# A change to a kernel

A Trainium2 kernel in Tile for eight cores. Each change is traced through the code before it is run; then its result is given, and at the end why.

## The inputs

From the reference program:

~~~python
kernel_name = 'mk_perceiver_d1_seqx_r4_c0166e'
~~~

The reference program's inputs, by name, type and shape, before any split over the cores:

~~~text
x: bfloat16 [8, 64, 256]
ctx_768: bfloat16 [8, 1601, 192]
L0_xattn_Wq: bfloat16 [256, 1024]
L0_xattn_Wk: bfloat16 [192, 1024]
L0_xattn_Wv: bfloat16 [192, 1024]
L0_xattn_Wo: bfloat16 [1024, 256]
L0_xattn_bo: bfloat16 [256]
L0_attn_norm_w: bfloat16 [256]
L0_attn_x_proj_w: bfloat16 [144, 256]
L0_attn_dt_proj_w: bfloat16 [256, 16]
L0_attn_dt_proj_b: bfloat16 [256]
L0_attn_A_log: bfloat16 [256, 64]
L0_attn_D: bfloat16 [256]
L0_attn_out_proj_w: bfloat16 [256, 256]
L0_ffn_weight: bfloat16 [256, 256]
L0_ffn_bias: bfloat16 [256]
~~~

## The kernel

This version passes the check below. Lines that stand in the diff are not repeated here, as marked.

~~~python
from concourse import mybir
BF = mybir.dt.bfloat16
F = mybir.dt.float32
I32 = mybir.dt.int32
# ... lines 5 to 13 stand in the diff
def kernel(tc, ins, outs):
    nc = tc.nc
    V, S, G, T = nc.vector, nc.scalar, nc.gpsimd, nc.tensor
# ... lines 17 to 179 stand in the diff
        V.tensor_scalar(sc[:], am[:], 1.0 / 7.5, 1e-30, op0=OP.mult, op1=OP.max)
        rc = tl([p, nb], F, "rc" + tag)
        V.reciprocal(rc[:], sc[:])
        v = tl([p, nb, 32], F, "v" + tag)
        V.tensor_tensor(v[:], src, rc[:].unsqueeze(2).to_broadcast([p, nb, 32]), op=OP.mult)
        m = tl([p, nb, 32], F, "m" + tag)
        V.tensor_scalar(m[:].bitcast(I32), v[:].bitcast(I32), 0x7F800000, None, op0=OP.bitwise_and)
        V.tensor_scalar(m[:], m[:], 1.0, 1.5 * 2.0 ** 20, op0=OP.max, op1=OP.mult)
# ... lines 188 to 389 stand in the diff
        cc.remote_dma_broadcast_einops(every[:], mine[:], remote_sem=recv, repeat="R p f -> S p R f")
        cc.wait_inc(recv, 16, acquire=[every[:]])
    nc.sync.dma_start(out=out[:, :, :].rearrange("b q d -> q b d"), in_=every[:])
    sb_cm.__exit__(None, None, None)
~~~

## The check

Each version is built for the chip and then run in the instruction-level simulator with its race detector on. The run must end, and the outputs must be finite and agree with the reference within bounds. A version can fail by a data race, a semaphore race, a deadlock, NaN or inf, wrong values, a read of memory that it has not written, or a refusal by the build. The simulator fills memory that was never written with NaN and refuses most reads of bytes that still belong to an earlier tile. Tile gives a tile its slot at its first write; tiles of one tag take their slots in the order in which the code first writes them, while other ready work may be reordered; a deadlock over slots is found when the kernel is built.

## Change 1, to the kernel above

~~~diff
--- before.py
+++ after.py
@@ -5,9 +5,11 @@
 ACT = mybir.ActivationFunctionType
 OP = mybir.AluOpType
 AX = mybir.AxisListType
-N_KEY = 1601
 KT = 13
-LAST = N_KEY - 12 * 128
+LAST = 1601 - 12 * 128
+NQ = 32
+PW = 416
+C0 = 16
 def input_shard_spec():
     b = ("core_a", "core_b", "hbm")
     return {"x": (b, None, None), "ctx_768": (b, None, None)}
@@ -17,163 +19,181 @@
     out = outs[0]
     sb_cm = tc.sbuf_pool(name="sb", bufs=1)
     sb = sb_cm.__enter__()
+    ps_cm = tc.psum_pool(name="ps", bufs=1)
+    ps = ps_cm.__enter__()
+    tiles = {}
     def tl(shape, dt, name):
-        return sb.tile(shape, dt, name=name)
+        if name not in tiles:
+            tiles[name] = sb.tile(shape, dt, name=name)
+        return tiles[name]
+    def pt(shape, dt, name, tag="gen", bufs=4):
+        return ps.tile(shape, dt, name=name, tag=tag, bufs=bufs)
     S.preload_act_table_set("natural_log_exp_and_others")
     x_in = tl([64, 256], BF, "x_in")
-    ctx = tl([128, KT, 200], BF, "ctx")
+    ctx = tl([128, 6, PW], BF, "ctx")
+    ctxl = tl([LAST, 200], BF, "ctxl")
     wq = tl([128, 2, 1024], BF, "wq")
-    wkA = tl([128, 1024], BF, "wkA")
-    wkB = tl([64, 1024], BF, "wkB")
-    wvA = tl([128, 1024], BF, "wvA")
-    wvB = tl([128, 1024], BF, "wvB")
+    wk = tl([96, 2, 1024], BF, "wk")
+    wv = tl([96, 2, 1024], BF, "wv")
     wo = tl([128, 8, 256], BF, "wo")
     bo = tl([1, 256], BF, "bo")
     nw = tl([128, 2], BF, "nw")
-    xpw0 = tl([128, 256], BF, "xpw0")
-    xpw1 = tl([16, 256], BF, "xpw1")
+    xpd = tl([16, 256], BF, "xpd")
+    xbc = tl([128, 256], BF, "xbc")
     dtw = tl([128, 2, 16], BF, "dtw")
-    dtb = tl([128, 2], BF, "dtb")
+    dtb = tl([1, 256], BF, "dtb")
     alog = tl([128, 2, 64], BF, "alog")
     dD = tl([128, 2], BF, "dD")
     opw = tl([128, 2, 256], BF, "opw")
     fw = tl([128, 2, 256], BF, "fw")
     fb = tl([1, 256], BF, "fb")
-    nc.sync.dma_start(out=x_in[:], in_=ins["x"][0, :, :])
+    def row(nm):
+        return ins[nm][:].rearrange("(o d) -> o d", o=1)
     cx = ins["ctx_768"]
-    nc.scalar.dma_start(out=wkA[:], in_=ins["L0_xattn_Wk"][0:128, :])
-    nc.scalar.dma_start(out=wkB[:], in_=ins["L0_xattn_Wk"][128:192, :])
-    nc.sync.dma_start(out=wq[:], in_=ins["L0_xattn_Wq"][:, :].rearrange("(k p) f -> p k f", p=128))
-    main = cx[0, 0:1536, :].rearrange("(p t) c -> p t c", p=128)
-    nc.sync.dma_start(out=ctx[:, 0:6, 0:192], in_=main[:, 0:6, :])
-    nc.scalar.dma_start(out=ctx[:, 6:12, 0:192], in_=main[:, 6:12, :])
-    nc.sync.dma_start(out=ctx[0:LAST, 12, 0:192], in_=cx[0, 1536:1601, :])
-    G.dma_start(out=alog[:], in_=ins["L0_attn_A_log"][:, :].rearrange("(k p) n -> p k n", p=128))
-    G.dma_start(out=xpw0[:], in_=ins["L0_attn_x_proj_w"][0:128, :])
-    G.dma_start(out=xpw1[:], in_=ins["L0_attn_x_proj_w"][128:144, :])
-    G.dma_start(out=dtw[:], in_=ins["L0_attn_dt_proj_w"][:, :].rearrange("(k p) r -> p k r", p=128))
-    G.dma_start(out=opw[:], in_=ins["L0_attn_out_proj_w"][:, :].rearrange("(k p) d -> p k d", p=128))
-    G.dma_start(out=fw[:], in_=ins["L0_ffn_weight"][:, :].rearrange("(k p) d -> p k d", p=128))
-    for t, nm in ((nw, "L0_attn_norm_w"), (dtb, "L0_attn_dt_proj_b"), (dD, "L0_attn_D")):
-        with nc.allow_non_contiguous_dma(reason="small vectors"):
-            G.dma_start(out=t[:], in_=ins[nm][:].rearrange("(k p) -> p k", p=128))
-    G.dma_start(out=bo[:], in_=ins["L0_xattn_bo"][:].rearrange("(o d) -> o d", o=1))
-    G.dma_start(out=fb[:], in_=ins["L0_ffn_bias"][:].rearrange("(o d) -> o d", o=1))
-    nc.sync.dma_start(out=wvA[:], in_=ins["L0_xattn_Wv"][0:128, :])
-    nc.sync.dma_start(out=wvB[0:64, :], in_=ins["L0_xattn_Wv"][128:192, :])
-    nc.sync.dma_start(out=wo[:], in_=ins["L0_xattn_Wo"][:, :].rearrange("(k p) d -> p k d", p=128))
+    main = cx[0, 0:1536, :].rearrange("(p t) c -> p (t c)", p=128)
+    D = nc.sync.dma_start
+    D(out=x_in[:], in_=ins["x"][0, :, :])
+    D(out=wk[:], in_=ins["L0_xattn_Wk"][:, :].rearrange("(k p) f -> p k f", p=96))
+    D(out=wq[:], in_=ins["L0_xattn_Wq"][:, :].rearrange("(k p) f -> p k f", p=128))
+    for i in range(2):
+        D(out=ctx[:, 3 * i:3 * i + 3, C0:C0 + 384],
+          in_=main[:, 1152 * i:1152 * i + 1152].rearrange("p (t c) -> p t c", c=384))
+    D(out=ctxl[:, 1:193], in_=cx[0, 1536:1601, :])
+    D(out=xpd[:], in_=ins["L0_attn_x_proj_w"][0:16, :])
+    D(out=xbc[:], in_=ins["L0_attn_x_proj_w"][16:144, :])
+    D(out=dtw[:], in_=ins["L0_attn_dt_proj_w"][:, :].rearrange("(k p) r -> p k r", p=128))
+    D(out=opw[:], in_=ins["L0_attn_out_proj_w"][:, :].rearrange("(k p) d -> p k d", p=128))
+    with nc.allow_non_contiguous_dma(reason="small vectors"):
+        D(out=nw[:], in_=ins["L0_attn_norm_w"][:].rearrange("(k p) -> p k", p=128))
+        D(out=dD[:], in_=ins["L0_attn_D"][:].rearrange("(k p) -> p k", p=128))
+    D(out=wv[:], in_=ins["L0_xattn_Wv"][:, :].rearrange("(k p) f -> p k f", p=96))
+    D(out=wo[:], in_=ins["L0_xattn_Wo"][:, :].rearrange("(k p) d -> p k d", p=128))
+    D(out=bo[:], in_=row("L0_xattn_bo"))
+    D(out=dtb[:], in_=row("L0_attn_dt_proj_b"))
+    D(out=alog[:], in_=ins["L0_attn_A_log"][:, :].rearrange("(k p) n -> p k n", p=128))
+    D(out=fw[:], in_=ins["L0_ffn_weight"][:, :].rearrange("(k p) d -> p k d", p=128))
+    D(out=fb[:], in_=row("L0_ffn_bias"))
+    eps = tl([64, 3], F, "eps")
+    G.memset(eps[:, 0:1], 1e-5)
+    G.memset(eps[:, 1:2], 1e-11)
     idf = tl([128, 128], F, "idf")
     G.memset(idf[:], 0.0)
     G.affine_select(out=idf[:], in_=idf[:], compare_op=OP.not_equal, fill=1.0, base=0,
                     pattern=[[-1, 128]], channel_multiplier=1)
     idb = tl([128, 128], BF, "idb")
     G.tensor_copy(idb[:], idf[:])
+    G.memset(ctx[:, :, C0 - 1:C0], 1.0)
+    G.memset(ctx[:, :, C0 + 384:C0 + 385], 1.0)
+    G.memset(ctxl[:, 0:1], 1.0)
     ones1 = tl([1, 64], BF, "ones1")
     G.memset(ones1[:], 1.0)
-    G.memset(ctx[:, :, 192:193], 1.0)
-    G.memset(wvB[64:128, :], 0.0)
-    ctxTA = tl([128, KT, 128], BF, "ctxTA")
-    ctxTB = tl([128, KT, 128], BF, "ctxTB")
-    G.memset(ctxTB[64:128], 0.0)
-    qtA = tl([128, 1024], BF, "qtA")
-    qtB = tl([128, 1024], BF, "qtB")
-    G.memset(qtB[64:128, :], 0.0)
-    utA = tl([128, 1024], BF, "utA")
-    utB = tl([128, 1024], BF, "utB")
-    G.memset(utB[64:128, :], 0.0)
-    def ln_stats(src, tag):
-        st = tl([64, 6], F, "st" + tag)
-        V.bn_stats(st[:], src)
-        mv = tl([64, 2], F, "mv" + tag)
-        V.bn_aggr(mv[:], st[:])
-        return mv
-    epsln = tl([64, 1], F, "epsln")
-    G.memset(epsln[:], 1e-5)
-    epsrms = tl([64, 1], F, "epsrms")
-    G.memset(epsrms[:], 1e-6)
-    def rsqrt(src, eps, tag):
-        r = tl([64, 1], F, "rs" + tag)
-        S.activation(r[:], src, ACT.Ln, bias=eps[:])
-        S.activation(r[:], r[:], ACT.Exp, scale=-0.5)
-        return r
-    ps1_cm = tc.psum_pool(name="ps1", bufs=1, reuse_waits="tile")
-    ps1 = ps1_cm.__enter__()
-    mv = ln_stats(x_in[:], "1")
-    rstd = rsqrt(mv[:, 1:2], epsln, "1")
+    onec = tl([128, 1], F, "onec")
+    G.memset(onec[:], 1.0)
+    def ctx_rows(kt, n, aug):
+        if kt == 12:
+            return ctxl[0:n, 0:193] if aug else ctxl[0:n, 1:193]
+        o = C0 + 192 * (kt % 2)
+        if not aug:
+            return ctx[0:n, kt // 2, o:o + 192]
+        return ctx[0:n, kt // 2, o - 1:o + 192] if kt % 2 == 0 else ctx[0:n, kt // 2, o:o + 193]
+    def rows_of(kt):
+        return 128 if kt < 12 else LAST
+    st1 = tl([64, 6], F, "st1")
+    V.bn_stats(st1[:], x_in[:])
+    mv1 = tl([64, 2], F, "mv1")
+    V.bn_aggr(mv1[:], st1[:])
+    rs1 = tl([64, 1], F, "rs1")
+    S.activation(rs1[:], mv1[:, 1:2], ACT.Ln, bias=eps[:, 0:1])
+    S.activation(rs1[:], rs1[:], ACT.Exp, scale=-0.5)
     xn1 = tl([64, 256], BF, "xn1")
-    V.tensor_scalar(xn1[:], x_in[:], mv[:, 0:1], rstd[:], op0=OP.subtract, op1=OP.mult)
-    px = ps1.tile([128, 2, 64], BF, name="tr", bufs=2)
+    V.tensor_scalar(xn1[:], x_in[:], mv1[:, 0:1], rs1[:], op0=OP.subtract, op1=OP.mult)
+    px = pt([128, 2, 64], BF, "px")
     for k in range(2):
         T.transpose(px[:, k, :], xn1[:, k * 128:(k + 1) * 128], idb[0:64, 0:64])
     xn1T = tl([128, 2, 64], BF, "xn1T")
     V.tensor_copy(xn1T[:], px[:])
     wkT = tl([128, 8, 192], BF, "wkT")
     for g in range(2):
-        pw = ps1.tile([128, 4, 192], BF, name="tr", bufs=2)
+        pw = pt([128, 4, 192], BF, "pw")
         for i in range(4):
             hp = 4 * g + i
-            T.transpose(pw[:, i, 0:128], wkA[:, hp * 128:(hp + 1) * 128], idb[:])
-            T.transpose(pw[:, i, 128:192], wkB[:, hp * 128:(hp + 1) * 128], idb[0:64, 0:64])
-        S.activation(wkT[:, 4 * g:4 * g + 4, :], pw[:], ACT.Copy)
-    pq = ps1.tile([128, 8, 64], F, name="pq")
+            for k in range(2):
+                T.transpose(pw[:, i, k * 96:(k + 1) * 96], wk[:, k, hp * 128:(hp + 1) * 128], idb[0:96, 0:96])
+        (S.copy if g else V.tensor_copy)(wkT[:, 4 * g:4 * g + 4, :], pw[:])
+    pq = pt([128, 8, 64], F, "pq")
     for hp in range(8):
         for k in range(2):
             T.matmul(pq[:, hp, :], lhsT=wq[:, k, hp * 128:(hp + 1) * 128], rhs=xn1T[:, k, :],
                      start=(hp == 0 and k == 0), stop=(k == 1), skip_group_check=True)
     qT = tl([128, 8, 64], BF, "qT")
-    V.tensor_copy(qT[:], pq[:])
-    pqa = ps1.tile([128, 2, 8, 64], F, name="pqa")
-    pqb = ps1.tile([64, 2, 8, 64], F, name="pqb")
-    for hp in range(8):
+    V.tensor_copy(qT[:, 0:4], pq[:, 0:4])
+    V.tensor_copy(qT[:, 4:8], pq[:, 4:8])
+    qt = [tl([96, 2, 2, 8, NQ], BF, "qt%d" % i) for i in range(2)]
+    for k in range(2):
         for h2 in range(2):
+            pqt = pt([96, 8, 64], F, "pqt")
             r = slice(h2 * 64, h2 * 64 + 64)
-            T.matmul(pqa[:, h2, hp, :], lhsT=wkT[r, hp, 0:128], rhs=qT[r, hp, :],
-                     start=(hp == 0), stop=True, skip_group_check=True)
-    for hp in range(8):
-        for h2 in range(2):
-            r = slice(h2 * 64, h2 * 64 + 64)
-            T.matmul(pqb[:, h2, hp, :], lhsT=wkT[r, hp, 128:192], rhs=qT[r, hp, :],
-                     start=(hp == 0), stop=True, skip_group_check=True)
-    V.tensor_copy(qtA[:], pqa[:].rearrange("p a b q -> p (a b q)"))
-    S.activation(qtB[0:64, :], pqb[:].rearrange("p a b q -> p (a b q)"), ACT.Copy)
-    for g, (k0, k1) in enumerate(((0, 5), (5, 10), (10, 13))):
-        pt = ps1.tile([128, 5, 192], BF, name="tr", bufs=2)
+            for hp in range(8):
+                T.matmul(pqt[:, hp, :], lhsT=wkT[r, hp, k * 96:(k + 1) * 96], rhs=qT[r, hp, :],
+                         start=(hp == 0), stop=True, skip_group_check=True)
+            for i in range(2):
+                (V.tensor_copy if h2 else S.copy)(qt[i][:, k, h2], pqt[:, :, i * NQ:(i + 1) * NQ])
+    ctxT = tl([96, 2, KT * 128], BF, "ctxT")
+    for g, (k0, k1) in enumerate(((0, 4), (4, 8), (8, 12), (12, 13))):
+        pc = pt([96, 2, 4, 128], BF, "pc")
         for kt in range(k0, k1):
-            n = 128 if kt < 12 else LAST
-            T.transpose(pt[:, kt - k0, 0:n], ctx[0:n, kt, 0:128], idb[0:n, 0:n])
-        if k1 == 13:
-            V.tensor_copy(ctxTA[:, k0:12, :], pt[:, 0:2, 0:128])
-            V.tensor_copy(ctxTA[:, 12, 0:LAST], pt[:, 2, 0:LAST])
-        else:
-            V.tensor_copy(ctxTA[:, k0:k1, :], pt[:, 0:k1 - k0, 0:128])
-    for g, (k0, k1) in enumerate(((0, 7), (7, 13))):
-        pt = ps1.tile([64, 7, 128], BF, name="tr", bufs=2)
-        for kt in range(k0, k1):
-            n = 128 if kt < 12 else LAST
-            T.transpose(pt[:, kt - k0, 0:n], ctx[0:n, kt, 128:192], idb[0:n, 0:n])
-        if k1 == 13:
-            S.activation(ctxTB[0:64, k0:12, :], pt[:, 0:5, :], ACT.Copy)
-            S.activation(ctxTB[0:64, 12, 0:LAST], pt[:, 5, 0:LAST], ACT.Copy)
-        else:
-            S.activation(ctxTB[0:64, k0:k1, :], pt[:, 0:k1 - k0, :], ACT.Copy)
-    opwT = tl([128, 2, 256], BF, "opwT")
-    po = ps1.tile([128, 2, 256], BF, name="tr", bufs=2)
-    for k in range(2):
-        for o in range(2):
-            T.transpose(po[:, k, o * 128:(o + 1) * 128], opw[:, o, k * 128:(k + 1) * 128], idb[:])
-    V.tensor_copy(opwT[:], po[:])
-    xpwT = tl([128, 2, 144], BF, "xpwT")
-    pp = ps1.tile([128, 2, 144], BF, name="tr", bufs=2)
-    for k in range(2):
-        T.transpose(pp[:, k, 0:128], xpw0[:, k * 128:(k + 1) * 128], idb[:])
-        T.transpose(pp[:, k, 128:144], xpw1[:, k * 128:(k + 1) * 128], idb[0:16, 0:16])
-    V.tensor_copy(xpwT[:], pp[:])
-    dtwT = tl([16, 2, 128], BF, "dtwT")
-    pd = ps1.tile([16, 2, 128], BF, name="tr", bufs=2)
-    for k in range(2):
-        T.transpose(pd[:, k, :], dtw[:, k, :], idb[:])
-    V.tensor_copy(dtwT[:], pd[:])
-    def quantize(src, p, nb, dst, tag, eng=V):
+            n = rows_of(kt)
+            for k in range(2):
+                T.transpose(pc[:, k, kt - k0, 0:n], ctx_rows(kt, n, False)[:, k * 96:(k + 1) * 96], idb[0:n, 0:n])
+        w = (k1 - k0) * 128 if k1 < 13 else LAST
+        V.tensor_copy(ctxT[:, 0, k0 * 128:k0 * 128 + w], pc[:, 0].rearrange("p a b -> p (a b)")[:, 0:w])
+        S.copy(ctxT[:, 1, k0 * 128:k0 * 128 + w], pc[:, 1].rearrange("p a b -> p (a b)")[:, 0:w])
+    def prep_scan_weights():
+        nwf = tl([128, 2], F, "nwf")
+        G.tensor_copy(nwf[:], nw[:])
+        xbcT = tl([128, 2, 128], BF, "xbcT")
+        pp = pt([128, 2, 128], BF, "pp")
+        for k in range(2):
+            T.transpose(pp[:, k, :], xbc[:, k * 128:(k + 1) * 128], idb[:])
+        for k in range(2):
+            V.tensor_scalar(xbcT[:, k, :], pp[:, k, :], nwf[:, k:k + 1], None, op0=OP.mult)
+        dtwT = tl([16, 256], BF, "dtwT")
+        pd = pt([16, 2, 128], BF, "pd")
+        for k in range(2):
+            T.transpose(pd[:, k, :], dtw[:, k, :], idb[:])
+        V.tensor_copy(dtwT[:], pd[:].rearrange("p k d -> p (k d)"))
+        wdl = tl([128, 2, 256], BF, "wdl")
+        pl = pt([128, 2, 256], F, "pl")
+        for k in range(2):
+            T.matmul(pl[:, k, :], lhsT=xpd[:, k * 128:(k + 1) * 128], rhs=dtwT[:], start=True, stop=True,
+                     skip_group_check=True)
+        for k in range(2):
+            V.tensor_scalar(wdl[:, k, :], pl[:, k, :], nwf[:, k:k + 1], None, op0=OP.mult)
+        opwT = tl([128, 2, 256], BF, "opwT")
+        po = pt([128, 2, 256], BF, "po")
+        for k in range(2):
+            for o in range(2):
+                T.transpose(po[:, k, o * 128:(o + 1) * 128], opw[:, o, k * 128:(k + 1) * 128], idb[:])
+        V.tensor_copy(opwT[:], po[:])
+        expA = tl([128, 2, 64], BF, "expA")
+        S.activation(expA[:], alog[:], ACT.Exp)
+        m32 = tl([128, 32], BF, "m32")
+        m8 = tl([128, 8], BF, "m8")
+        mg = tl([128, 8], F, "mg")
+        with nc.allow_low_precision(reason="zeros and ones"):
+            V.tensor_reduce(m32[:], idf[:].rearrange("p (g j) -> p j g", g=4), axis=AX.X, op=OP.add)
+            V.tensor_reduce(m8[:], idf[:].rearrange("p (g j) -> p j g", g=16), axis=AX.X, op=OP.add)
+        V.tensor_reduce(mg[:], idf[:].rearrange("p (h g j) -> p g h j", h=2, g=8), axis=AX.XY, op=OP.add)
+        mk1 = tl([128, 32, 34], BF, "mk1")
+        mk2 = tl([128, 8, 32], BF, "mk2")
+        G.tensor_copy(mk1[:], m32[:].unsqueeze(2).to_broadcast([128, 32, 34]))
+        G.tensor_copy(mk2[:], m8[:].unsqueeze(2).to_broadcast([128, 8, 32]))
+        for i in range(2):
+            G.memset(tl([128, 4, 128], BF, "lb%d" % i)[:], 0.0)
+            G.memset(tl([128, NQ, 2], BF, "cbd%d" % i)[:], 0.0)
+            G.memset(tl([128, 2, 64], BF, "uT%d" % i)[:], 0.0)
+            G.memset(tl([128, 2, 34], BF, "dtr%d" % i)[:], 1e36)
+    def quantize(src, p, nb, dst, tag):
         am = tl([p, nb], F, "am" + tag)
         V.tensor_reduce(am[:], src, axis=AX.X, op=OP.max, apply_absolute_value=True)
         sc = tl([p, nb], F, "sc" + tag)
@@ -188,202 +208,271 @@
         V.scalar_tensor_tensor(v[:], v[:], -(2.0 ** -20), m[:], op0=OP.add, op1=OP.add)
         V.tensor_tensor(v[:], v[:], m[:], op=OP.subtract)
         V.tensor_tensor(dst, v[:], sc[:].unsqueeze(2).to_broadcast([p, nb, 32]), op=OP.mult)
-    wd = tl([128, 2, 256], BF, "wd")
-    quantize(fw[:].rearrange("p k (b e) -> p (k b) e", e=32), 128, 16,
-             wd[:].rearrange("p k (b e) -> p (k b) e", e=32), "w")
-    wdT = tl([128, 2, 256], BF, "wdT")
-    po = ps1.tile([128, 2, 256], BF, name="tr", bufs=2)
-    for k in range(2):
-        for o in range(2):
-            T.transpose(po[:, k, o * 128:(o + 1) * 128], wd[:, o, k * 128:(k + 1) * 128], idb[:])
-    V.tensor_copy(wdT[:], po[:])
-    ps1_cm.__exit__(None, None, None)
-    m32 = tl([128, 32], BF, "m32")
-    with nc.allow_low_precision(reason="zeros and ones"):
-        V.tensor_reduce(m32[:], idf[:].rearrange("p (g j) -> p j g", g=4), axis=AX.X, op=OP.add)
-    mk1 = tl([128, 32, 64], BF, "mk1")
-    mk2 = tl([128, 32, 128], BF, "mk2")
-    G.tensor_copy(mk1[:], m32[:].unsqueeze(2).to_broadcast([128, 32, 64]))
-    G.tensor_copy(mk2[:], m32[:].unsqueeze(2).to_broadcast([128, 32, 128]))
-    expA = tl([128, 2, 64], BF, "expA")
-    S.activation(expA[:], alog[:], ACT.Exp)
-    lb = tl([128, 2, 128], BF, "lb")
-    G.memset(lb[:], 0.0)
-    cbd = tl([128, 64, 2], BF, "cbd")
-    G.memset(cbd[:], 0.0)
-    dtbf = tl([128, 2], F, "dtbf")
-    G.tensor_copy(dtbf[:], dtb[:])
-    ps2_cm = tc.psum_pool(name="ps2", bufs=1, reuse_waits="tile")
-    ps2 = ps2_cm.__enter__()
-    U = ps2.tile([128, 4, 2, 256], F, name="U")
-    for kt in range(KT):
-        n = 128 if kt < 12 else LAST
-        s = ps2.tile([128, 1024], F, name="s", bufs=2)
+    def prep_ffn_weights():
+        wd = tl([128, 2, 256], BF, "wd")
+        quantize(fw[:].rearrange("p k (b e) -> p (k b) e", e=32), 128, 16,
+                 wd[:].rearrange("p k (b e) -> p (k b) e", e=32), "w")
+        wdT = tl([128, 2, 256], BF, "wdT")
+        po = pt([128, 2, 256], BF, "po")
+        for k in range(2):
+            for o in range(2):
+                T.transpose(po[:, k, o * 128:(o + 1) * 128], wd[:, o, k * 128:(k + 1) * 128], idb[:])
+        V.tensor_copy(wdT[:], po[:])
+    den = tl([128, 8], F, "den")
+    def new_u():
+        return [pt([128, 2, 256], F, "U", tag="u", bufs=2) for _ in range(2)]
+    def ucol(kt):
+        return slice(1, 194) if kt % 2 else slice(0, 193)
+    def attend(i):
+        U = new_u()
+        for kt in range(KT):
+            n = rows_of(kt)
+            s = pt([128, 512], F, "s", tag="s", bufs=2)
+            for k in range(2):
+                T.matmul(s[0:n, :], lhsT=ctxT[:, k, kt * 128:kt * 128 + n],
+                         rhs=qt[i][:, k].rearrange("p a b q -> p (a b q)"), start=(k == 0), stop=(k == 1))
+            p = sb.tile([128, 512], BF, name="p", bufs=4)
+            S.activation(p[0:n, :], s[0:n, :], ACT.Exp, scale=0.125)
+            for j in range(4):
+                T.matmul(U[j // 2][:, j % 2, ucol(kt)], lhsT=p[0:n, j * 128:(j + 1) * 128],
+                         rhs=ctx_rows(kt, n, True), start=(kt == 0 and j % 2 == 0), stop=(kt == KT - 1),
+                         skip_group_check=True)
+        return U
+    def attend_max(i):
+        U = new_u()
+        for j in range(4):
+            qcols = qt[i][:].rearrange("p k a b q -> p k (a b q)")
+            mx = tl([128, 4], F, "rowmax")
+            sp = []
+            for b in range(4):
+                w = min(512, 1601 - 512 * b)
+                s = pt([128, 512], F, "smax")
+                for k in range(2):
+                    T.matmul(s[:, 0:w], lhsT=qcols[:, k, j * 128:(j + 1) * 128],
+                             rhs=ctxT[:, k, 512 * b:512 * b + w], start=(k == 0), stop=(k == 1))
+                V.tensor_reduce(mx[:, b:b + 1], s[:, 0:w], axis=AX.X, op=OP.max)
+                sp.append(s)
+            nm = tl([128, 1], F, "nm")
+            V.tensor_reduce(nm[:], mx[:], axis=AX.X, op=OP.max)
+            V.tensor_scalar(nm[:], nm[:], -0.125, None, op0=OP.mult)
+            pr = tl([128, 1601], BF, "pr")
+            for b in range(4):
+                w = min(512, 1601 - 512 * b)
+                S.activation(pr[:, 512 * b:512 * b + w], sp[b][:, 0:w], ACT.Exp, bias=nm[:], scale=0.125)
+            for kt in range(KT):
+                n = rows_of(kt)
+                pp = pt([128, 128], BF, "pp", tag="s", bufs=2)
+                T.transpose(pp[0:n, :], pr[:, kt * 128:kt * 128 + n], idb[:])
+                p = tl([128, 128], BF, "pT%d" % (kt % 2))
+                V.tensor_copy(p[0:n, :], pp[0:n, :])
+                T.matmul(U[j // 2][:, j % 2, ucol(kt)], lhsT=p[0:n, :], rhs=ctx_rows(kt, n, True),
+                         start=(kt == 0 and j % 2 == 0), stop=(kt == KT - 1), skip_group_check=True)
+        return U
+    x1 = tl([64, 256], F, "x1")
+    yx = tl([128, 2, 64], BF, "yx")
+    def finish_attention(i, U):
+        rows = slice(i * NQ, (i + 1) * NQ)
+        rden = tl([128, 4], F, "rden%d" % i)
+        un = [tl([128, 2, 192], BF, "un%d%d" % (i, b)) for b in range(2)]
+        for b in range(2):
+            dd = den[:, i * 4 + 2 * b:i * 4 + 2 * b + 2]
+            V.tensor_reduce(dd, U[b][:, :, 0:194:193], axis=AX.X, op=OP.add)
+            V.reciprocal(rden[:, 2 * b:2 * b + 2], dd)
+        for jj in range(2):
+            V.tensor_scalar(un[0][:, jj, :], U[0][:, jj, 1:193], rden[:, jj:jj + 1], None, op0=OP.mult)
+            S.activation(un[1][:, jj, :], U[1][:, jj, 1:193], ACT.Copy, scale=rden[:, 2 + jj:3 + jj])
+        uT = tl([96, 2, 16, NQ], BF, "uTa%d" % i)
+        for k in range(2):
+            pu = pt([96, 4, 128], BF, "pu")
+            for j in range(4):
+                T.transpose(pu[:, j, :], un[j // 2][:, j % 2, k * 96:(k + 1) * 96], idb[:])
+            (S.copy if k else V.tensor_copy)(uT[:, k].rearrange("p h q -> p (h q)"),
+                                             pu[:].rearrange("p a b -> p (a b)"))
+        poT = pt([128, 8, NQ], F, "poT")
+        for k in range(2):
+            for hp in range(8):
+                for h2 in range(2):
+                    h = 2 * hp + h2
+                    T.matmul(poT[h2 * 64:h2 * 64 + 64, hp, :], lhsT=wv[:, k, h * 64:(h + 1) * 64],
+                             rhs=uT[:, k, h2 * 8 + hp, :], start=(k == 0 and hp == 0), stop=(k == 1),
+                             skip_group_check=True)
+        oT = tl([128, 8, NQ], BF, "oT%d" % i)
+        V.tensor_copy(oT[:], poT[:])
+        p1 = pt([64, 256], F, "p1")
+        T.matmul(p1[rows], lhsT=ones1[:, 0:NQ], rhs=bo[:], start=True, stop=False)
+        T.matmul(p1[rows], lhsT=idb[0:64, rows], rhs=x_in[:], start=False, stop=False)
+        for hp in range(8):
+            T.matmul(p1[rows], lhsT=oT[:, hp, :], rhs=wo[:, hp, :], start=False, stop=(hp == 7))
+        return p1
+    def scan_front(i, p1):
+        rows = slice(i * NQ, (i + 1) * NQ)
+        n = str(i)
+        st = tl([64, 6], F, "st2")
+        V.bn_stats(st[rows], p1[rows])
+        mv = tl([64, 2], F, "mv2")
+        V.bn_aggr(mv[rows], st[rows])
+        fac = tl([64, 2], F, "fac")
+        S.activation(fac[rows, 1:2], mv[rows, 1:2], ACT.Ln, bias=eps[rows, 1:2], scale=1.0 + 1e-6)
+        S.activation(fac[rows, 0:1], mv[rows, 1:2], ACT.Ln, bias=eps[rows, 0:1])
+        S.activation(fac[rows], fac[rows], ACT.Exp, scale=-0.5)
+        xr = tl([64, 256], BF, "xr")
+        V.tensor_scalar(xr[rows], p1[rows], mv[rows, 0:1], fac[rows, 1:2], op0=OP.subtract, op1=OP.mult)
+        S.copy(x1[rows], p1[rows])
+        ln2 = tl([64, 256], BF, "ln2")
+        G.tensor_scalar(ln2[rows], x1[rows], mv[rows, 0:1], fac[rows, 0:1], op0=OP.subtract, op1=OP.mult)
+        px = pt([128, 2, NQ], BF, "pxr")
+        for k in range(2):
+            T.transpose(px[:, k, :], xr[rows, k * 128:(k + 1) * 128], idb[rows, rows])
+        xrT = tl([128, 2, NQ], BF, "xrT" + n)
+        V.tensor_copy(xrT[:], px[:])
+        wdl, xbcT = tiles["wdl"], tiles["xbcT"]
+        pdt = pt([128, 2, NQ], F, "pdt")
+        for kk in range(2):
+            T.matmul(pdt[:, kk, :], lhsT=dtb[:, kk * 128:(kk + 1) * 128], rhs=ones1[:, 0:NQ],
+                     start=(kk == 0), stop=False, skip_group_check=True)
+            for k in range(2):
+                T.matmul(pdt[:, kk, :], lhsT=wdl[:, k, kk * 128:(kk + 1) * 128], rhs=xrT[:, k, :],
+                         start=False, stop=(k == 1), skip_group_check=True)
+        pbc = pt([128, 128], F, "pbc")
         for h in range(2):
-            c = slice(h * 512, h * 512 + 512)
-            T.matmul(s[0:n, c], lhsT=ctxTA[:, kt, 0:n], rhs=qtA[:, c], start=True, stop=False)
+            for k in range(2):
+                T.matmul(pbc[h * 64:h * 64 + NQ, 0:64], lhsT=xrT[:, k, :], rhs=xbcT[:, k, 0:64],
+                         start=(k == 0), stop=(k == 1), skip_group_check=True)
         for h in range(2):
-            c = slice(h * 512, h * 512 + 512)
-            T.matmul(s[0:n, c], lhsT=ctxTB[:, kt, 0:n], rhs=qtB[:, c], start=False, stop=True)
-        p = sb.tile([128, 1024], BF, name="p", bufs=3)
-        S.activation(p[0:n, :], s[0:n, :], ACT.Exp, scale=0.125)
-        for j in range(8):
-            T.matmul(U[:, j // 2, j % 2, 0:193], lhsT=p[0:n, j * 128:(j + 1) * 128], rhs=ctx[0:n, kt, 0:193],
-                     start=(kt == 0 and j % 2 == 0), stop=(kt == KT - 1), skip_group_check=True)
-    rden = tl([128, 8], F, "rden")
-    V.reciprocal(rden[:].rearrange("p (a b) -> p a b", b=2), U[:, :, :, 192])
-    un = tl([128, 8, 192], BF, "un")
-    for j in range(8):
-        if j % 2 == 0:
-            V.tensor_scalar(un[:, j, :], U[:, j // 2, j % 2, 0:192], rden[:, j:j + 1], None, op0=OP.mult)
-        else:
-            S.activation(un[:, j, :], U[:, j // 2, j % 2, 0:192], ACT.Copy, scale=rden[:, j:j + 1])
-    ps2_cm.__exit__(None, None, None)
-    ps3_cm = tc.psum_pool(name="ps3", bufs=1, reuse_waits="tile")
-    ps3 = ps3_cm.__enter__()
-    pua = ps3.tile([128, 1024], BF, name="pua")
-    pub = ps3.tile([64, 1024], BF, name="pub")
-    for j in range(8):
-        T.transpose(pua[:, j * 128:(j + 1) * 128], un[:, j, 0:128], idb[:])
-        T.transpose(pub[:, j * 128:(j + 1) * 128], un[:, j, 128:192], idb[:])
-    V.tensor_copy(utA[:], pua[:])
-    S.activation(utB[0:64, :], pub[:], ACT.Copy)
-    poT = ps3.tile([128, 8, 64], F, name="poT")
-    for kk, (w, u) in enumerate(((wvA, utA), (wvB, utB))):
-        for hp in range(8):
-            for h2 in range(2):
-                h = 2 * hp + h2
-                T.matmul(poT[h2 * 64:h2 * 64 + 64, hp, :], lhsT=w[:, h * 64:(h + 1) * 64],
-                         rhs=u[:, (h2 * 8 + hp) * 64:(h2 * 8 + hp) * 64 + 64],
-                         start=(kk == 0 and hp == 0), stop=(kk == 1), skip_group_check=True)
-    oT = tl([128, 8, 64], BF, "oT")
-    V.tensor_copy(oT[:], poT[:])
-    p1 = ps3.tile([64, 256], F, name="p1")
-    T.matmul(p1[:], lhsT=ones1[:], rhs=bo[:], start=True, stop=False)
-    T.matmul(p1[:], lhsT=idb[0:64, 0:64], rhs=x_in[:], start=False, stop=False)
-    for hp in range(8):
-        T.matmul(p1[:], lhsT=oT[:, hp, :], rhs=wo[:, hp, :], start=False, stop=(hp == 7))
-    mv2 = ln_stats(p1[:], "2")
-    rstd2 = rsqrt(mv2[:, 1:2], epsln, "2")
-    x1 = tl([64, 256], F, "x1")
-    S.activation(x1[:], p1[:], ACT.Copy)
-    ln2 = tl([64, 256], BF, "ln2")
-    V.tensor_scalar(ln2[:], p1[:], mv2[:, 0:1], rstd2[:], op0=OP.subtract, op1=OP.mult)
-    ms = tl([64, 1], F, "ms")
-    V.tensor_scalar(ms[:], mv2[:, 1:2], rstd2[:], rstd2[:], op0=OP.mult, op1=OP.mult)
-    rr = rsqrt(ms[:], epsrms, "r")
-    xr = tl([64, 256], BF, "xr")
-    V.tensor_scalar(xr[:], ln2[:], rr[:], None, op0=OP.mult)
-    pt2 = ps3.tile([128, 4, 64], BF, name="pt2")
-    for k in range(2):
-        T.transpose(pt2[:, 2 + k, :], xr[:, k * 128:(k + 1) * 128], idb[0:64, 0:64])
-    for k in range(2):
-        T.transpose(pt2[:, k, :], ln2[:, k * 128:(k + 1) * 128], idb[0:64, 0:64])
-    xnT = tl([128, 2, 64], BF, "xnT")
-    V.tensor_tensor(xnT[:], pt2[:, 2:4, :], nw[:].unsqueeze(2).to_broadcast([128, 2, 64]), op=OP.mult)
-    xD = tl([128, 2, 64], F, "xD")
-    V.tensor_tensor(xD[:], pt2[:, 0:2, :], dD[:].unsqueeze(2).to_broadcast([128, 2, 64]), op=OP.mult)
-    ppr = ps3.tile([128, 256], F, name="ppr")
-    for k in range(2):
-        T.matmul(ppr[0:16, 0:64], lhsT=xpwT[:, k, 0:16], rhs=xnT[:, k, :], start=(k == 0), stop=(k == 1))
-    dlo = tl([16, 64], BF, "dlo")
-    V.tensor_copy(dlo[:], ppr[0:16, 0:64])
-    pdt = ps3.tile([128, 2, 64], F, name="pua")
-    for k in range(2):
-        T.matmul(pdt[:, k, :], lhsT=dtwT[:, k, :], rhs=dlo[:], start=True, stop=True)
-    pbc = ps3.tile([128, 2, 64], F, name="pub")
-    for h in range(2):
-        for k in range(2):
-            T.matmul(pbc[h * 64:h * 64 + 64, 0, :], lhsT=xnT[:, k, :], rhs=xpwT[:, k, 16:80],
-                     start=(k == 0), stop=(k == 1))
-    for h in range(2):
-        for k in range(2):
-            T.matmul(pbc[h * 64:h * 64 + 64, 1, :], lhsT=xpwT[:, k, 80:144], rhs=xnT[:, k, :],
-                     start=(k == 0), stop=(k == 1))
-    z = tl([128, 2, 64], F, "z")
-    for k in range(2):
-        V.tensor_scalar(z[:, k, :], pdt[:, k, :], dtbf[:, k:k + 1], None, op0=OP.add)
-    ez = tl([128, 2, 64], F, "ez")
-    V.scalar_tensor_tensor(ez[:], z[:], -1.0, z[:], op0=OP.mult, op1=OP.min)
-    S.activation(ez[:], ez[:], ACT.Exp)
-    S.activation(ez[:], ez[:], ACT.Ln, bias=1.0)
-    dt = tl([128, 2, 64], BF, "dt")
-    V.scalar_tensor_tensor(dt[:], z[:], 0.0, ez[:], op0=OP.max, op1=OP.add)
-    for h in range(2):
-        for g in range(2):
-            r = slice(h * 64 + g * 32, h * 64 + g * 32 + 32)
-            S.activation(lb[r, g, h * 64:h * 64 + 64], pbc[r, 0, :], ACT.Copy)
-    for h in range(2):
-        S.activation(cbd[h * 64:h * 64 + 64, :, h], pbc[h * 64:h * 64 + 64, 1, :], ACT.Copy)
-    uT = tl([128, 2, 64], BF, "uT")
-    V.tensor_tensor(uT[:], dt[:], xnT[:], op=OP.mult)
-    pu = ps3.tile([128, 128], BF, name="pt2")
-    T.transpose(pu[:], uT[:].rearrange("p k t -> p (k t)"), idb[:])
-    u = tl([128, 128], BF, "u")
-    S.activation(u[:], pu[:], ACT.Copy)
-    dtr = tl([128, 2, 64], BF, "dtr")
-    V.tensor_copy(dtr[:], dt[:])
-    V.memset(dtr[:, :, 0:1], 1e36)
-    bd1 = tl([128, 2, 32, 64], BF, "bd1")
-    for k in range(2):
-        V.tensor_tensor(bd1[:, k], mk1[:], dtr[:, k, :].unsqueeze(1).to_broadcast([128, 32, 64]), op=OP.mult)
-    bd2 = tl([128, 32, 128], BF, "bd2")
-    V.tensor_tensor(bd2[:], mk2[:], u[:].unsqueeze(1).to_broadcast([128, 32, 128]), op=OP.mult)
-    ps3_cm.__exit__(None, None, None)
-    ps4_cm = tc.psum_pool(name="ps4", bufs=1, reuse_waits="tile")
-    ps4 = ps4_cm.__enter__()
-    H = tl([128, 128, 64], BF, "H")
-    px2 = ps4.tile([64, 256], F, name="px2")
-    T.matmul(px2[:], lhsT=idf[0:64, 0:64], rhs=x1[:], start=True, stop=False)
-    for ch in range(8):
-        r = slice((ch // 2) * 32, (ch // 2) * 32 + 32)
-        e = sb.tile([128, 16, 64], BF, name="e", bufs=3)
+            for k in range(2):
+                T.matmul(pbc[h * 64:h * 64 + 64, 64:64 + NQ], lhsT=xbcT[:, k, 64:128], rhs=xrT[:, k, :],
+                         start=(k == 0), stop=(k == 1), skip_group_check=True)
+        az = tl([128, 2, NQ], F, "az" + n)
+        S.activation(az[:], pdt[:], ACT.Abs)
+        S.activation(az[:], az[:], ACT.Exp, scale=-1.0)
+        S.activation(az[:], az[:], ACT.Ln, bias=1.0)
+        dtr = tiles["dtr" + n]
+        o = 1 - i
+        V.scalar_tensor_tensor(dtr[:, :, 1:NQ + 1 - o], pdt[:, :, o:], 0.0, az[:, :, o:], op0=OP.max, op1=OP.add)
+        dt = tl([128, 2, NQ], BF, "dt" + n)
+        V.scalar_tensor_tensor(dt[:], pdt[:], 0.0, az[:], op0=OP.max, op1=OP.add)
+        xw = tl([128, 2, NQ], BF, "xw" + n)
+        G.tensor_tensor(xw[:], xrT[:], nw[:].unsqueeze(2).to_broadcast([128, 2, NQ]), op=OP.mult)
+        uT = tiles["uT" + n]
+        V.tensor_tensor(uT[:, :, 0:NQ], dt[:], xw[:], op=OP.mult)
+        pu = pt([128, 128], BF, "puu")
+        T.transpose(pu[:], uT[:].rearrange("p k t -> p (k t)"), idb[:])
+        u = tl([128, 128], BF, "u" + n)
+        S.copy(u[:], pu[:])
+        lb, cbd, mg = tiles["lb" + n], tiles["cbd" + n], tiles["mg"]
+        for h in range(2):
+            r = slice(h * 64, h * 64 + NQ)
+            V.tensor_tensor(lb[r, :, h * 64:h * 64 + 64], pbc[r, 0:64].unsqueeze(1).to_broadcast([NQ, 4, 64]),
+                            mg[r, 0:4].unsqueeze(2).to_broadcast([NQ, 4, 64]), op=OP.mult)
+        for h in range(2):
+            r = slice(h * 64, h * 64 + 64)
+            S.copy(cbd[r, :, h], pbc[r, 64:64 + NQ])
+        return ln2
+    def scan(i):
+        n = str(i)
+        seg = NQ + i
+        mk1, mk2, expA = tiles["mk1"], tiles["mk2"], tiles["expA"]
+        dtr, u, lb = tiles["dtr" + n], tiles["u" + n], tiles["lb" + n]
+        H = tl([128, 128, seg], BF, "H" + n)
+        for jb in range(4):
+            j0 = jb * 8
+            bd1 = sb.tile([128, 2, 8, 34], BF, name="bd1", bufs=2)
+            V.tensor_tensor(bd1[:, :, :, 0:seg], mk1[:, j0:j0 + 8, 0:seg].unsqueeze(1).to_broadcast([128, 2, 8, seg]),
+                            dtr[:, :, 0:seg].unsqueeze(2).to_broadcast([128, 2, 8, seg]), op=OP.mult)
+            bd2 = sb.tile([128, 8, 4, 8], BF, name="bd2", bufs=2)
+            uv = u[:].rearrange("p (r j) -> p r j", r=4)[:, :, j0:j0 + 8]
+            V.tensor_tensor(bd2[:], mk2[:].rearrange("p t (r j) -> p t r j", r=4),
+                            uv.unsqueeze(1).to_broadcast([128, 8, 4, 8]), op=OP.mult)
+            for r in range(4):
+                rs = slice(r * 32, r * 32 + 32)
+                d0 = r * 32 + j0
+                pa = pt([128, 8, seg], F, "pa")
+                for k in range(2):
+                    T.matmul(pa[k * 64:k * 64 + 64], lhsT=expA[rs, k, :], rhs=bd1[rs, k, :, 0:seg],
+                             start=True, stop=True, tile_position=(r * 32, k * 64))
+                e = sb.tile([128, 8 * seg], BF, name="e", bufs=4)
+                S.activation(e[:], pa[:].rearrange("p d t -> p (d t)"), ACT.Exp, scale=-1.0)
+                pb = pt([128, 8, seg], F, "pb")
+                if i:
+                    T.matmul(pb[:, :, 0], lhsT=idb[:], rhs=tiles["H0"][:, d0:d0 + 8, NQ - 1],
+                             start=True, stop=True, skip_group_check=True)
+                for g in range(4):
+                    T.matmul(pb[:, :, i + g * 8:i + g * 8 + 8].rearrange("p d t -> p t d"), lhsT=lb[:, g, :],
+                             rhs=bd2[:, :, r, :], start=(g == 0 and not i), stop=True, skip_group_check=True)
+                V.tensor_tensor_scan(H[:, d0:d0 + 8, :].rearrange("p d t -> p (d t)"), e[:],
+                                     pb[:].rearrange("p d t -> p (d t)"), 0.0, op0=OP.mult, op1=OP.add)
+        return H
+    def scan_out(i, H, ln2):
+        rows = slice(i * NQ, (i + 1) * NQ)
+        pl = pt([128, 2, NQ], BF, "pl2")
+        for k in range(2):
+            T.transpose(pl[:, k, :], ln2[rows, k * 128:(k + 1) * 128], idb[rows, rows])
+        xD = tl([128, 2, NQ], F, "xD%d" % i)
+        V.tensor_tensor(xD[:], pl[:], dD[:].unsqueeze(2).to_broadcast([128, 2, NQ]), op=OP.mult)
+        cbd = tiles["cbd%d" % i]
+        yT = pt([128, NQ, 2], F, "yT")
+        for t in range(NQ):
+            T.matmul(yT[:, t, :], lhsT=H[:, :, t + i], rhs=cbd[:, t, :], start=True, stop=True, skip_group_check=True)
+        V.tensor_tensor(yx[:, :, rows], yT[:].rearrange("p t k -> p k t"), xD[:], op=OP.add)
+    mine = tl([64, 256], BF, "mine")
+    def finish():
+        px2 = pt([64, 256], F, "px2")
+        T.matmul(px2[:], lhsT=idf[0:64, 0:64], rhs=x1[:], start=True, stop=False)
+        for k in range(2):
+            T.matmul(px2[:], lhsT=yx[:, k, :], rhs=tiles["opwT"][:, k, :], start=False, stop=(k == 1))
+        st = tl([64, 6], F, "st3")
+        V.bn_stats(st[:], px2[:])
+        mv = tl([64, 2], F, "mv3")
+        V.bn_aggr(mv[:], st[:])
+        rs = tl([64, 1], F, "rs3")
+        S.activation(rs[:], mv[:, 1:2], ACT.Ln, bias=eps[:, 0:1])
+        S.activation(rs[:], rs[:], ACT.Exp, scale=-0.5)
+        x2 = tl([64, 256], F, "x2")
+        S.copy(x2[:], px2[:])
+        ln3 = tl([64, 256], F, "ln3")
+        V.tensor_scalar(ln3[:], px2[:], mv[:, 0:1], rs[:], op0=OP.subtract, op1=OP.mult)
+        xd = tl([64, 256], BF, "xd")
+        quantize(ln3[:].rearrange("p (b e) -> p b e", e=32), 64, 8,
+                 xd[:].rearrange("p (b e) -> p b e", e=32), "x")
+        pxd = pt([128, 2, 64], BF, "pxd")
+        for k in range(2):
+            T.transpose(pxd[:, k, :], xd[:, k * 128:(k + 1) * 128], idb[0:64, 0:64])
+        xdT = tl([128, 2, 64], BF, "xdT")
+        V.tensor_copy(xdT[:], pxd[:])
+        pf = pt([64, 256], F, "pf")
+        T.matmul(pf[:], lhsT=idf[0:64, 0:64], rhs=x2[:], start=True, stop=False)
+        T.matmul(pf[:], lhsT=ones1[:], rhs=fb[:], start=False, stop=False)
+        for k in range(2):
+            T.matmul(pf[:], lhsT=xdT[:, k, :], rhs=tiles["wdT"][:, k, :], start=False, stop=(k == 1))
+        V.tensor_copy(mine[:], pf[:])
+    def after_attention(i, U):
+        return scan_front(i, finish_attention(i, U))
+    U0 = attend(0)
+    prep_scan_weights()
+    l0 = after_attention(0, U0)
+    U1 = attend(1)
+    l1 = after_attention(1, U1)
+    okd = tl([128, 8], F, "okd")
+    V.tensor_scalar(okd[:], den[:], 1e-18, None, op0=OP.is_ge)
+    V.scalar_tensor_tensor(okd[:], den[:], 1e18, okd[:], op0=OP.is_le, op1=OP.mult)
+    okm = tl([128, 1], F, "okm")
+    V.tensor_reduce(okm[:], okd[:], axis=AX.X, op=OP.min)
+    pok = pt([1, 1], F, "pok")
+    T.matmul(pok[:], lhsT=okm[:], rhs=onec[:], start=True, stop=True)
+    oki = tl([1, 1], I32, "oki")
+    V.tensor_copy(oki[:], pok[:])
+    H0 = scan(0)
+    prep_ffn_weights()
+    scan_out(0, H0, l0)
+    scan_out(1, scan(1), l1)
+    finish()
+    good = nc.values_load(oki[0:1, 0:1], min_val=0, max_val=128)
+    with tc.If(good < 128):
         for i in range(2):
-            pa = ps4.tile([128, 8, 64], F, name="pa", bufs=2)
-            for k in range(2):
-                j0 = (ch % 2) * 16 + i * 8
-                T.matmul(pa[k * 64:k * 64 + 64], lhsT=expA[r, k, :], rhs=bd1[r, k, j0:j0 + 8, :],
-                         start=True, stop=True, tile_position=(r.start, k * 64))
-            S.activation(e[:, i * 8:i * 8 + 8, :], pa[:], ACT.Exp, scale=-1.0)
-        pb = ps4.tile([128, 16, 64], F, name="pb", bufs=2)
-        for i in range(2):
-            d0 = ch * 16 + i * 8
-            for g in range(2):
-                T.matmul(pb[:, i * 8:i * 8 + 8, g * 32:g * 32 + 32].rearrange("p d t -> p t d"),
-                         lhsT=lb[:, g, :], rhs=bd2[:, :, d0:d0 + 8], start=(g == 0), stop=(g == 1),
-                         skip_group_check=True)
-        V.tensor_tensor_scan(H[:, ch * 16:ch * 16 + 16, :].rearrange("p d t -> p (d t)"),
-                             e[:].rearrange("p d t -> p (d t)"), pb[:].rearrange("p d t -> p (d t)"),
-                             0.0, op0=OP.mult, op1=OP.add)
-    yT = ps4.tile([128, 64, 2], F, name="yT")
-    for t in range(64):
-        T.matmul(yT[:, t, :], lhsT=H[:, :, t], rhs=cbd[:, t, :], start=True, stop=True, skip_group_check=True)
-    yx = tl([128, 2, 64], BF, "yx")
-    V.tensor_tensor(yx[:], yT[:].rearrange("p t k -> p k t"), xD[:], op=OP.add)
-    for k in range(2):
-        T.matmul(px2[:], lhsT=yx[:, k, :], rhs=opwT[:, k, :], start=False, stop=(k == 1))
-    mv3 = ln_stats(px2[:], "3")
-    rstd3 = rsqrt(mv3[:, 1:2], epsln, "3")
-    x2 = tl([64, 256], F, "x2")
-    S.activation(x2[:], px2[:], ACT.Copy)
-    ln3 = tl([64, 256], F, "ln3")
-    V.tensor_scalar(ln3[:], px2[:], mv3[:, 0:1], rstd3[:], op0=OP.subtract, op1=OP.mult)
-    xd = tl([64, 256], BF, "xd")
-    quantize(ln3[:].rearrange("p (b e) -> p b e", e=32), 64, 8,
-             xd[:].rearrange("p (b e) -> p b e", e=32), "x")
-    pxd = ps4.tile([128, 2, 64], BF, name="yT")
-    for k in range(2):
-        T.transpose(pxd[:, k, :], xd[:, k * 128:(k + 1) * 128], idb[0:64, 0:64])
-    xdT = tl([128, 2, 64], BF, "xdT")
-    V.tensor_copy(xdT[:], pxd[:])
-    pf = ps4.tile([64, 256], F, name="px2")
-    T.matmul(pf[:], lhsT=idf[0:64, 0:64], rhs=x2[:], start=True, stop=False)
-    T.matmul(pf[:], lhsT=ones1[:], rhs=fb[:], start=False, stop=False)
-    for k in range(2):
-        T.matmul(pf[:], lhsT=xdT[:, k, :], rhs=wdT[:, k, :], start=False, stop=(k == 1))
-    mine = tl([64, 256], BF, "mine")
-    V.tensor_copy(mine[:], pf[:])
-    ps4_cm.__exit__(None, None, None)
+            ln2 = after_attention(i, attend_max(i))
+            scan_out(i, scan(i), ln2)
+        finish()
+    ps_cm.__exit__(None, None, None)
     every = tl([64, 8, 256], BF, "every")
     with tc.collective(replica_groups=[list(range(8))], shared_outs=[every[:]], sems=1) as cc:
         (recv,) = cc.sems
~~~

### Trace

1. Hunks, in order.
   - Constants: `NQ=32`, `PW=416`, `C0=16` replace `N_KEY`.
   - Pool: one PSUM pool with tags "gen" (4), "u" (2) and "s" (2). `tl` now caches tiles by name.
   - Loads: context packed two rows per 384-column block with ones at columns 15 and 400; `ctxl` for the tail; `wk`/`wv` split 96+96.
   - Front: `qt`, `ctxT` rebuilt. `prep_scan_weights` adds `wdl`, `xbcT`, masks and zeroed `lb`, `cbd`, `uT`, plus `dtr` at 1e36.
   - Attention and scan run per half of 32 queries, with a carry from `H0`.
   - A denominator guard and a `tc.If` fallback with `attend_max`; then `finish`.

2. PSUM space. "gen"+"u"+"s" is 4+2+2 = 8 slots. Largest tiles: `pq` 8·64·4 = 2048 bytes, `pc` 2·4·128·2 = 2048, `U` 2·256·4 = 2048, `s` 2048, `pl` 2048, `pb` at seg 33 is 8·33·4 = 1056. Each fits one 2 KiB bank, so eight banks hold everything. SBUF shrinks (`mk2`, `bd2`, the old `H`), so no sum is needed.

3. Context indices. For kt=0, o=16 and the augmented slice is 15:208: one, then 192 values. For kt=1, o=208 and the slice is 208:401: 192 values, then the one at 400. For kt=12, `ctxl[0:65, 0:193]` starts with its one. `ucol` gives 0:193 for even kt and 1:194 for odd. Context sums land in columns 1..192 always, even ones in 0, odd ones in 193. `U[b][:, :, 0:194:193]` picks exactly 0 and 193, so the denominator is complete.

4. Are column 193 and the j%2==1 half initialised? Only kt=0, j even has `start`. The Trainium skill's PSUM page says this clears bits over the whole bank for the quadrants written, and a later flagless matmul overwrites where the bit is clear. At kt=1 column 193 has a clear bit, so it is overwritten, then accumulates at kt=3. Both halves are sound.

5. Projection order. `pqt` per (k, h2) is its own bank, so row tiles 0 and 64 do not share a live bank. `qt` columns are (h2, hp, q); block j of 128 holds four heads of 32. `pu` flattened gives (h2·8+hp)·32+q, and `uT[:, k, h2 * 8 + hp, :]` reads that with `wv` head 2hp+h2. `poT` starts at k=0, hp=0 for each h2, clearing quadrants 0–1 and 2–3 separately. Consistent.

6. Tail transposes have n=65, an odd count; the following half-word is zeroed, inside the 128-wide block. The copy takes w=65, and scores read `ctxT` up to 1601 only. No unwritten column is read.

7. Normalisation. The old value is (x−m)·rstd/sqrt(var·rstd²+1e-6), which equals (x−m)/sqrt(var(1+1e-6)+1e-11). The new `Ln` has scale 1+1e-6 and bias 1e-11. Column 2 of `eps` is never read. The norm weight moved into `wdl`, `xbcT` and `xw`; `xD` still comes from `ln2`. The algebra holds.

8. Softplus: |z|, exp(−), ln(1+) and max(z,0)+ equals the former form. `pdt` first matmul for kk=1 has `start=False` after kk=0 cleared the bank, so it overwrites. `scalar_tensor_tensor` takes one PSUM and one SBUF input, within the one-PSUM-input rule.

9. `dtr` indices. i=0: o=1, target 1:32 and source 1:32, 31 elements each. i=1: o=0, target 1:33, source 0:32. Element 0 stays 1e36, so the decay there is exp(−huge)=0 and the state resets per channel.

10. Scan operands. `mk1` selects j = p mod 32, `expA[rs]` contracts block r, so `pa` holds d = r·32+j0+j, equal to `d0`+j. `mg[p,g]` is 1 where (p mod 64)//8 = g; `mk2[p,t]` where p mod 8 = t. For p=64+13: g=1, t=5, column 1·8+5 = 13. Rows 32–63 and 96–127 of `lb` and `u` come from the zero memsets, not from unwritten memory.

11. Does the carry survive? For i=1, column 0 of `pb` gets `H0[:, d0:d0+8, 31]` with `start=True`; then g=0..3 write columns 1..8, 9..16, 17..24, 25..32 onto clear bits. All 33 are written. `scan_out` reads `H[:, :, t+1]`. For i=0, g=0 starts and column 0 is t=0. H0 is tile "H0" from `scan(0)`, written before.

12. Operand shapes. `bd1` and `bd2` products have three free dims besides partitions; the skill's Vector notes name three 3-D patterns for this instruction, and SBUF notes put the partition count in a separate field, so they fit. `p1[32:64]` and `xr[32:64]` start at quadrant boundaries, with matching identity `idb[32:64, 32:64]`. GpSimd's `ln2` and `xw` read SBUF only (`x1`, `xrT`).

13. Two engines on one bank: `pc[:, 0]` goes to Vector and `pc[:, 1]` to Scalar, in one bank; likewise `pq`, `p1`, `U[1]`. These are accesses of one tile, and Tile serialises same-bank pairs of engines within a tensor. No collision follows.

14. Slot deadlock? In `scan_front`, p1, pxr, pdt, pbc hold four "gen" slots; `puu` needs one of them. p1's readers (`bn_stats`, `xr`, `S.copy`) wait on nothing of `puu`. In the scan, `pa` frees after Exp and `pb` after the scan. In `attend_max` four `smax` fill "gen", while `pp` uses "s", and all four free after Exp before the next j. `U1` needs U0's slots, freed by `finish_attention(0)`, which precedes it. No cycle appears.

15. Cached names: could two uses collide? "uT0" and "uTa0", "mx" of quantize and "rowmax", "xd" and "xD0", "pT0" and `p` are distinct. Shared "fac", "xr", "ln2", "st2" differ by rows. No shape clash.

16. Guard. `okm` is 1 per row if every denominator lies in 1e-18..1e18; the matmul with `onec` gives 128 and `good < 128` is false. `oki` is written before `values_load`. The skill does not describe that loader's limits; it leaves some build risk, as does the branch body. Where it runs, the branch rewrites tiles and finally `mine`, before the collective.

17. Weighing: no fault was found. The riskiest new access is the carry column of `pb`, closed by `start=(g == 0 and not i)` after the `idb` matmul's `start=True`. Remaining doubt lies in the builder's treatment of the `If` and of 32-row tiles. The forecast is a pass.

Verdict before the run: it passes the check (chance of passing: 78 in 100).

### Result

The version passed the check.

## Why change 1 passed

A near version read memory that it had not written, or went out of bounds:

~~~text
concourse.bass_interp.WorkerFailure: Worker process crashed during simulation: 1 (exit code 1), 2 (exit code 1), 3 (exit code 1), 4 (exit code 1), 5 (exit code 1), 6 (exit code 1), 7 (exit code 1), 8 (exit code 1)
Worker 1 raised RuntimeError: Attempt to read data for psum tensor pbc_567 (id: 38) accessed memory that's potentially conflicting with
- poT_496 (line 30, id: 34)
(The other workers' errors are in this exception's `raised`, and on stderr.)
~~~

From that version to this one:

~~~diff
--- before.py
+++ after.py
@@ -342,5 +342,5 @@
             for k in range(2):
                 T.matmul(pbc[h * 64:h * 64 + 64, 64:64 + NQ], lhsT=xbcT[:, k, 64:128], rhs=xrT[:, k, :],
-                         start=False, stop=(k == 1), skip_group_check=True)
+                         start=(k == 0), stop=(k == 1), skip_group_check=True)
         az = tl([128, 2, NQ], F, "az" + n)
         S.activation(az[:], pdt[:], ACT.Abs)
~~~

The easiest place to break is `pbc` in `scan_front`. The first loop writes `pbc[h * 64:h * 64 + NQ, 0:64]`: 32 partitions, so `start=(k == 0)` clears only quadrants 0 and 2. The second writes `pbc[h * 64:h * 64 + 64, 64:64 + NQ]`: 64 partitions, so it also reaches quadrants 1 and 3, which no earlier matmul on this tile cleared.

The near version had `start=False` there. With four "gen" slots, the order poT, p1, pxr, pdt, pbc puts `pbc` in `poT`'s slot. `poT` had set bits in columns 0 to 255 on all quadrants, so the flagless matmul would add to its leftovers. The message names that pair: a read for `pbc_567` conflicting with `poT_496`.

The deciding rule is the Trainium skill's PSUM page: a starting matmul clears the written bits of the bank only on the quadrants it writes. `start=(k == 0)` now clears both quadrants of each half. It also clears the bits of the finished columns 0:64, but leaves their data, and nothing adds to them later.

By that page the near version would add stale sums to partitions 32–63 and 96–127 on a chip too, and `S.copy(cbd[r, :, h], pbc[r, 64:64 + NQ])` would take them (not run).

The trace in hindsight. The outcome was right, but the trace never tested the flags on `pbc`; step 14 names it only as a slot holder. Steps 4, 8 and 11 apply the clearing rule to `U`, `pdt` and `pb`, and step 5 counts quadrants for `poT`, yet the two widths in `pbc` are missed. Step 17 therefore ranks `pb` riskiest without that check.

Step 2 is false in listing the old `H` under "SBUF shrinks (`mk2`, `bd2`, the old `H`)": the old H took 128·64·2 = 16384 bytes per partition, while `H0` and `H1` take 8192 + 8448 = 16640. `mk2` and `bd2` do shrink.

Step 13 is false about `pq`: both of its copies, `V.tensor_copy(qT[:, 0:4], pq[:, 0:4])` and `V.tensor_copy(qT[:, 4:8], pq[:, 4:8])`, run on Vector, so Scalar never reads that bank. `pc`, `p1` and `U[1]` are read by both engines as it says.

Step 16's open doubt is settled as far as the build goes: `values_load` and `tc.If` were accepted. Whether the arm ran is not shown.

To carry over. When several matmul groups share a PSUM tile and write different partition ranges, check that each quadrant gets a starting matmul on that tile before any flagless one; a start on 32 partitions does not cover a later write of 64.
